# A change to a kernel

A Trainium2 kernel in raw Bass. Each change is traced through the code before it is run; then its result is given, and at the end why.

## The inputs

From the reference program:

~~~python
kernel_name = 'mk_conv_attn_hybrid_d2_conv_nchw256_r2_8558f2'
~~~

The reference program's inputs, by name, type and shape:

~~~text
x: float32 [8, 128, 32, 32]
L0_conv_dw_w: float32 [128, 1, 3, 3]
L0_conv_dw_b: float32 [128]
L0_conv_om_w: float32 [216, 128]
L0_conv_om_b: float32 [216]
L0_conv_vp_w: float32 [128, 128]
L0_conv_vp_b: float32 [128]
L0_conv_op_w: float32 [128, 128]
L1_attn_Wq: float32 [128, 256]
L1_attn_bq: float32 [256]
L1_attn_Wk: float32 [128, 256]
L1_attn_bk: float32 [256]
L1_attn_Wv: float32 [128, 128]
L1_attn_bv: float32 [128]
L1_attn_Wo: float32 [128, 128]
L1_attn_bo: float32 [128]
L1_attn_rel_bias: float32 [8, 65]
L1_attn_ln1_g: float32 [128]
L1_attn_ln1_b: float32 [128]
L1_attn_W_lin: float32 [128, 128]
L1_attn_b_lin: float32 [128]
L1_attn_ln2_g: float32 [128]
L1_attn_ln2_b: float32 [128]
L1_ffn_Wr: float32 [128, 8]
L1_ffn_br: float32 [8]
L1_ffn_ln_g: float32 [8, 128]
L1_ffn_ln_b: float32 [8, 128]
L1_ffn_W1: float32 [8, 128, 512]
L1_ffn_b1: float32 [8, 512]
L1_ffn_W2: float32 [8, 512, 128]
L1_ffn_b2: float32 [8, 128]
~~~

## The kernel

This version passes the check below. Parts that the changes do not touch are left out, as marked.

~~~python
from contextlib import ExitStack
import concourse.bass as bass
from concourse import mybir
ALU = mybir.AluOpType
ACT = mybir.ActivationFunctionType
AX = mybir.AxisListType
F32 = mybir.dt.float32
I32 = mybir.dt.int32
BF16 = mybir.dt.bfloat16
U32 = mybir.dt.uint32
P = 128
IMAGES, SIDE = 8, 32
PIX = SIDE * SIDE
TOK = IMAGES * PIX
CH = 512
HALF = SIDE // 2
NCH = TOK // CH
TPC = CH // P
GROUPS, CG, K = 8, 16, 9
GK = GROUPS * K
WIN5 = 25
PAD3, PAD5 = SIDE + 2, SIDE + 4
HEADS, DK, DV = 8, 32, 16
REACH = 32
QB = 32
QW = QB + 2 * REACH
UB = 4
EXPERTS, HID = 8, 512
HC = HID // P
NEG = -1e9
REGION = TOK + P
BLOCKS = 2 * TOK // P + EXPERTS
# ... lines 33 to 35 left out
ROW = P + 4
NBX = 8
EPS = 1e-5
def sb(nc, st, name, shape, dt=F32):
    return st.enter_context(nc.sbuf_tensor(name, shape, dt))
def ps(nc, st, name, shape=(P, CH), dt=F32):
    return st.enter_context(nc.psum_tensor(name, list(shape), dt))
def sem(nc, st, name):
    return st.enter_context(nc.semaphore(name))
def front(nc, d, X, VP, OM, flag):
    with ExitStack() as st:
        ident = sb(nc, st, "f_ident", [P, P])
# ... lines 48 to 69 left out
        PT = 3
# ... lines 71 to 78 left out
        cleared = sem(nc, st, "f_cleared")
# ... lines 80 to 90 left out
        biased = sem(nc, st, "f_biased")
# ... lines 92 to 99 left out
        with nc.Block() as block:
# ... lines 101 to 139 left out
            def _(dve):
# ... lines 141 to 144 left out
                for n in range(IMAGES):
                    dve.wait_ge(x_in[n // 2], 32)
                    for h in range(2):
                        last = dve.bn_stats(stats[:, n, h, :], X[:, n * PIX + h * CH:n * PIX + (h + 1) * CH])
                    last.then_inc(folded, 1)
                for n in range(IMAGES):
                    dve.wait_ge(folded, n + 1)
                    last = dve.bn_aggr(mv[:, n, :], stats[:, n, :, :])
# ... lines 153 to 167 left out
                def taps(n, j):
# ... lines 169 to 171 left out
                    for k in range(PT, K):
                        for h in range(2):
                            out = omin[j][:, h * CH:(h + 1) * CH].rearrange("p (a b) -> p a b", a=HALF)
                            src = xnp[j][:, k // 3 + h * HALF:k // 3 + (h + 1) * HALF, k % 3:k % 3 + SIDE]
                            if k == PT:
                                dve.wait_ge(dw_done, n * 2 + h + 1)
                                before = p_dw[h][:].rearrange("p (a b) -> p a b", a=HALF)
                            else:
                                dve.wait_ge(tap_done, n * TD + 2 * (k - PT - 1) + h + 1)
                                before = out
# ... lines 182 to 207 left out
            def _(pe):
# ... lines 209 to 217 left out
                def offsets(n, j):
                    if not isinstance(n, int) or n:
                        pe.wait_ge(om_out, n * 4)
                    for q in range(4):
                        pe.wait_ge(tap_done, n * TD + (TD - 1 + q // 2))
                        for t in range(2):
                            last = pe.matmul(p_om[q][:, t * 3 * GK:(t + 1) * 3 * GK],
# ... lines 225 to 227 left out
                def image(n, j):
# ... lines 229 to 235 left out
                    for h in range(2):
                        if not isinstance(n, int) or n:
                            pe.wait_ge(tap_done, n * TD - TD + h + 1)
                        for k in range(PT):
                            last = pe.matmul(p_dw[h][:], diag[k][:],
# ... lines 241 to 250 left out
def sample_fast(nc, d, X, VP, OM):
    ROWS = 3 * GROUPS * 5
    pool_taps = (1, 5, 8, 12, 15, 19, 22)
    dve_taps = [t for t in range(WIN5) if t not in pool_taps]
    TAPS = dict(a=dve_taps[1::2], b=dve_taps[0::2], c=pool_taps)
    kind = {t: k for k in TAPS for t in TAPS[k]}
# ... lines 257 to 261 left out
    with ExitStack() as st:
        ident = sb(nc, st, "s_ident", [P, P], BF16)
# ... lines 264 to 267 left out
        MY = sb(nc, st, "s_MY", [P, 3, TPC, GK])
        PR = sb(nc, st, "s_PR", [P, 3, 3, TPC, GK])
# ... lines 270 to 277 left out
        NB = 5
# ... lines 279 to 284 left out
        cleared = sem(nc, st, "s_cleared")
# ... lines 286 to 317 left out
        with nc.Block() as block:
# ... lines 319 to 325 left out
            def _(pool):
# ... lines 327 to 329 left out
                def chunk(c, j, n):
                    for t in range(WIN5):
                        if kind[t] == "b" and t != TAPS["b"][0]:
                            b = TAPS["b"].index(t)
                            pool.wait_ge(mul, c * ND + dve_taps.index(t) + 1)
                            if b == 1:
                                if not known(c) or c >= 2:
                                    pool.wait_ge(outp, c - 1)
                                before = prod_b[0][:]
                            else:
                                pool.wait_ge(summed, c * (NBT - 1) + b - 1)
                                before = acc[j][:]
# ... lines 342 to 405 left out
            def _(dve):
                flat = "p r t k -> p r (t k)"
                WEIGHT_STEPS = 17
                def weights(c, k):
# ... lines 410 to 421 left out
                    elif k < 6:
                        if k == 3:
                            dve.wait_ge(step, b + 3)
                        for r, q, op in (((0, 2, ALU.max), (1, 2, ALU.max)), ((2, 2, ALU.max), (0, 0, ALU.min)),
                                         ((1, 0, ALU.min), (2, 0, ALU.min)))[k - 3]:
                            ins = dve.scalar_tensor_tensor(PR[:, r, q], ox, 0.0, MY[:, r], op, ALU.mult)
# ... lines 428 to 459 left out
                def multiply(c, n, h, t):
# ... lines 461 to 473 left out
                    dve.tensor_tensor(out[:].rearrange("p (a b) -> p a b", a=HALF),
                                      p_bc[t % NB][:].rearrange("p (a b) -> p a b", a=HALF),
                                      window(n, h, t), ALU.mult).then_inc(mul, 1)
# ... lines 477 to 503 left out
            def _(pe):
                pe.wait_ge(cast, 2)
                def turn(c, r):
                    if r == 0:
                        pe.wait_ge(low, c + 1)
                    if not known(c) or c * 3 + r:
                        pe.wait_ge(stored, c * 3 + r)
                    for q in range(2 * r, min(2 * r + 2, 5)):
                        for t in range(TPC):
                            last = pe.transpose(p_tr[0:ROWS, q % 2, t * P:(t + 1) * P],
                                                parts[:, t, q].rearrange("p a b -> p (a b)"), ident[:])
                    last.then_inc(turned, 1)
# ... lines 516 to 567 left out
def sample_general(nc, d, X, VP, OM, flag):
    TPI = PIX // P
    with ExitStack() as st:
        ident = sb(nc, st, "g_ident", [P, P])
# ... lines 572 to 579 left out
        AGT = sb(nc, st, "g_AGT", [P, TPI, P])
        VC = sb(nc, st, "g_VC", [P, PIX])
        VT = sb(nc, st, "g_VT", [P, TPI, P])
        S = sb(nc, st, "g_S", [P, P])
        ST = sb(nc, st, "g_ST", [P, P])
        p_tr = [ps(nc, st, f"g_ptr{i}") for i in range(2)]
        p_s = ps(nc, st, "g_ps", (P, P))
# ... lines 587 to 605 left out
        with nc.Block() as block:
            @block.sync
            def _(sp):
                far = sp.value_load(flag[0:1, 0:1])
                with sp.If(far > 0):
                    for n in range(IMAGES):
                        sp.dma_start(X[:, n * PIX:(n + 1) * PIX], d["x"][n]).then_inc(w_in, 16)
                    for dst, src in ((ident, "c_ident"), (opT, "op_wT"), (pix, "c_pixel"), (kern, "c_kernel"),
                                     (line, "c_line")):
                        sp.dma_start(dst[:], d[src]).then_inc(w_in, 16)
                sp.nop()
            @block.vector
            def _(dve):
                far = dve.value_load(flag[0:1, 0:1])
                with dve.If(far > 0):
                    dve.wait_ge(w_in, 16 * (IMAGES + 5))
                    with dve.Fori(0, IMAGES) as n:
# ... lines 623 to 626 left out
                        with dve.Fori(0, TPI) as t:
# ... lines 628 to 641 left out
                            dve.tensor_tensor(
                                W[0][:], W[0][:], OM[:, bass.ds(c, 1), 2 * GK:3 * GK]
                                .rearrange("p o k -> p k o").to_broadcast([P, GK, SIDE]),
                                ALU.mult).then_inc(part, 1)
                            with dve.Fori(0, GROUPS) as g:
                                cg = c * GROUPS + g
                                dve.wait_ge(turned, cg * 2)
                                for k in range(K):
# ... lines 650 to 654 left out
                                    dve.tensor_tensor(out, wy, wx, ALU.mult).then_inc(part, 1)
# ... lines 656 to 662 left out
                            dve.tensor_copy(S[:], p_s[:]).then_inc(sout, 1)
# ... lines 664 to 670 left out
            def _(act):
                far = act.value_load(flag[0:1, 0:1])
                with act.If(far > 0):
                    with act.Fori(0, IMAGES) as n:
                        for h in range(2):
                            act.wait_ge(vturn, n + 1)
                            act.activation(VT[:, h * 4:h * 4 + 4].rearrange("p m c -> p (m c)"), p_tr[h][:],
                                           ACT.Copy).then_inc(vout, 1)
                        with act.Fori(0, TPI) as t:
# ... lines 680 to 686 left out
                            with act.Fori(0, GROUPS) as g:
                                cg = c * GROUPS + g
                                act.wait_ge(applied, cg)
                                for h in range(2):
                                    act.wait_ge(turned, cg * 2 + h + 1)
                                    act.activation(AGT[:, h * 4:h * 4 + 4].rearrange("p m c -> p (m c)"),
                                                   p_tr[h][:], ACT.Copy).then_inc(moved, 1)
                act.nop()
            @block.tensor
            def _(pe):
                far = pe.value_load(flag[0:1, 0:1])
                with pe.If(far > 0):
                    pe.wait_ge(w_in, 16 * (IMAGES + 5))
                    with pe.Fori(0, IMAGES) as n:
                        pe.wait_ge(image, n + 1)
                        pe.wait_ge(moved, n * (TPI * (2 + 2 * GROUPS)))
                        for m in range(TPI):
                            last = pe.transpose(p_tr[m // 4][:, (m % 4) * P:(m % 4 + 1) * P],
                                                VC[:, m * P:(m + 1) * P], ident[:])
                        last.then_inc(vturn, 1)
                        with pe.Fori(0, TPI) as t:
                            c = n * TPI + t
                            with pe.Fori(0, GROUPS) as g:
# ... lines 710 to 713 left out
                                for m in range(TPI):
                                    last = pe.transpose(p_tr[m // 4][:, (m % 4) * P:(m % 4 + 1) * P],
                                                        AG[:, m * P:(m + 1) * P], ident[:])
                                    if m % 4 == 3:
                                        last.then_inc(turned, 1)
                                pe.wait_ge(moved, c * (2 + 2 * GROUPS) + 2 + 2 * g + 2)
                                for m in range(TPI):
                                    last = pe.matmul(p_s[:, bass.ds(g * CG, CG)], AGT[:, m, :],
                                                     VT[:, m, bass.ds(g * CG, CG)],
                                                     start=(m == 0), stop=(m == TPI - 1))
                                last.then_inc(applied, 1)
                            pe.wait_ge(sout, c + 1)
                            pe.transpose(p_st[:], S[:], ident[:]).then_inc(sturn, 1)
# ... lines 727 to 746 left out
        self.ident = sb(nc, st, "k_ident", [P, P])
        self.eps = sb(nc, st, "k_eps", [P, 1])
def token_norm(nc, d, X, XA, const):
    LAGS = 1
    with ExitStack() as st:
        center, ones, eps = const.center, const.ones, const.eps
        sq = [sb(nc, st, f"n_sq{k}", [P, CH]) for k in range(4)]
        p_c = [ps(nc, st, f"n_pc{k}") for k in range(4)]
        p_v = [ps(nc, st, f"n_pv{k}") for k in range(4)]
        w_in = sem(nc, st, "n_w_in")
        cleared = sem(nc, st, "n_cleared")
# ... lines 758 to 762 left out
        with nc.Block() as block:
            @block.sync
            def _(sp):
                for dst, src in ((center, "c_center"), (ones, "c_ones"), (const.ident, "c_ident")):
                    sp.dma_start(dst[:], d[src]).then_inc(w_in, 16)
            @block.gpsimd
            def _(pool):
                nc.gpsimd.memset(eps[:], EPS).then_inc(cleared, 1)
                nc.gpsimd.memset(XA[:, :, 0:REACH], 0.0).then_inc(cleared, 1)
                nc.gpsimd.memset(XA[:, :, REACH + PIX:], 0.0).then_inc(cleared, 1)
# ... lines 773 to 787 left out
            def _(act):
                act.preload_act_table_set("natural_log_exp_and_others")
                act.wait_ge(cleared, 3)
                def step(s, k, h):
# ... lines 792 to 796 left out
                    if within(s - 1):
                        b = (k - 1) % 4
                        act.wait_ge(varied, s)
                        act.activation(sq[b][:], p_v[b][:], ACT.Ln, bias=eps[:]).then_inc(inverted, 1)
# ... lines 801 to 804 left out
            def _(dve):
                with dve.Fori(0, NCH // 4) as i:
                    for k in range(4):
                        c = i * 4 + k
                        dve.wait_ge(inverted, c * 2 + 2)
                        off = REACH + (k % 2) * CH
                        dve.tensor_tensor(XA[:, bass.ds(i * 2 + k // 2, 1), off:off + CH]
                                          .rearrange("p o w -> p (o w)"), p_c[k][:], sq[k][:],
                                          ALU.mult).then_inc(written, 1)
def attention(nc, d, XA, const):
    PADA = PIX + 2 * REACH
    VW = DV + 1
    NU = TOK // (UB * QB)
# ... lines 818 to 824 stand in the diff
        wq = sb(nc, st, "a_wq", [P, 2, P])
        wk = sb(nc, st, "a_wk", [P, 2, P])
        wv = sb(nc, st, "a_wv", [P, P])
        wo = sb(nc, st, "a_wo", [P, P])
        bq = sb(nc, st, "a_bq", [P, 2])
# ... lines 830 to 838 stand in the diff
        PT = [sb(nc, st, f"a_PT{b}", [QW, NT, P]) for b in range(2)]
        nm = sb(nc, st, "a_nm", [P, 2, NT])
# ... lines 841 to 851 stand in the diff
        cleared = sem(nc, st, "a_cleared")
        staged = sem(nc, st, "a_staged")
        made = sem(nc, st, "a_made")
        act_took = sem(nc, st, "a_act_took")
        dve_took = sem(nc, st, "a_dve_took")
        scored = sem(nc, st, "a_scored")
        biased = sem(nc, st, "a_biased")
        maxed = sem(nc, st, "a_maxed")
        powered = sem(nc, st, "a_powered")
        turned = sem(nc, st, "a_turned")
        pt_dve = sem(nc, st, "a_pt_dve")
        pt_act = sem(nc, st, "a_pt_act")
        mixed = sem(nc, st, "a_mixed")
        scaled = sem(nc, st, "a_scaled")
        oturned = sem(nc, st, "a_oturned")
        ostored = sem(nc, st, "a_ostored")
        NW = 8
        LEAD = [(0, "q", 0, 0), (0, "q", 1, 0), (0, "k", 0, 0), (0, "k", 1, 0), (0, "v", 0, 0), (0, "v", 1, 0),
                (0, "v", 2, 0), (0, "v", 3, 0), (0, "k", 0, 1), (0, "k", 1, 1)]
        def plan(s):
            known = isinstance(s, int)
            ahead, keys, out = not known or s + 1 < NS, not known or s + 2 < NS, not known or s > 0
            return ([(0, "q", m, s + 1) for m in range(2)] * ahead + [(1, "k", m, s + 2) for m in range(2)] * keys
                    + [(2, "v", m, s + 1) for m in range(2)] * ahead + [(2, "o", 0, s - 1)] * out
                    + [(3, "v", m, s + 1) for m in range(2, 4)] * ahead)
        PER = len(plan(1))
        FIRST = len(LEAD) + len(plan(0))
        def start(s):
            if not isinstance(s, int) or 0 < s <= NS - 2:
                return s * PER + (FIRST - PER), s * (PER - 2) + (FIRST - 4 - (PER - 2)), s * 2 + 2
            kinds = [x[1] for x in LEAD + [y for h in range(s) for y in plan(h)]]
            return len(kinds), len(kinds) - kinds.count("q"), kinds.count("q")
        def numbered(s, unit=None):
            lead = isinstance(s, int) and s < 0
            items = LEAD if lead else plan(s)
            n0, d0, a0 = (0, 0, 0) if lead else start(s)
            if lead:
                before = []
            elif isinstance(s, int) and s == 0:
                before = [x[1] for x in LEAD]
            else:
                prev = plan(s - 1)
                before = [x[1] for x in prev] if len(prev) >= 3 else [x[1] for x in plan(s - 2) + prev]
            kinds = before + [x[1] for x in items]
            listed = []
            for i, item in enumerate(items):
                bank = (n0 + i) % 3 if isinstance(n0, int) else (FIRST + i) % 3
                here = [x[1] for x in items[:i]]
                at = len(before) + i - 3
                need = None
                if at >= 0:
                    q = kinds[at] == "q"
                    tail = kinds[at + 1:len(before) + i]
                    back = tail.count("q") if q else len(tail) - tail.count("q")
                    now = (a0 + here.count("q")) if q else (d0 + len(here) - here.count("q"))
                    need = (act_took if q else dve_took, now - back)
                if unit is None or item[0] == unit:
                    listed.append((item, n0 + i, bank, need))
            return listed
        def halves(eng, body):
            for s in range(2):
                body(s, s)
            with eng.Fori(0, (NS - 4) // 4) as i:
                for k in range(4):
                    body(i * 4 + (k + 2), (k + 2) % 4, i * 2 + (k + 2) // 2)
            for s in range(NS - 2, NS):
                body(s, s % 4)
        with nc.Block() as block:
            @block.sync
            def _(sp):
                for dst, src in ((wq, "wq"), (wk, "wk"), (wv, "wv"), (wo, "wo"), (bq, "bq"),
                                 (bk, "bk"), (bo, "bo")):
# ... lines 924 to 961 stand in the diff
                        pe.wait_ge(*need)
                    out = p_m[bank]
                    if kind in "qk":
                        w = wq if kind == "q" else wk
                        n, h = (img[kind] if img else (s // 2, s % 2))
                        src = XA[:, bass.ds(n, 1), REACH + h * CH:REACH + (h + 1) * CH] \
                            .rearrange("p o w -> p (o w)")
                        last = pe.matmul(out[:], w[:, m, :], src, start=True, stop=True)
                    elif kind == "v":
                        pe.wait_ge(staged, s + 1)
                        j = img["ring"] if img else s % 2
                        for b in range(UB):
                            at = (m * UB + b) * QB
                            last = pe.matmul(out[0:QW, b * P:(b + 1) * P], XS[j][:, at:at + QW], wv[:],
                                             start=True, stop=True)
                    else:
                        pe.wait_ge(ostored, (s + 1) * US)
                        j = (img["ring"] if img else s % 2)
                        last = pe.matmul(out[:], wo[:], OT[j][:], start=True, stop=True)
                    last.then_inc(made, 1)
                def scores(t, place, u, lead):
                    j, kj, hf = place % 2, (place // 2) % 2, place % 2
# ... lines 984 to 999 stand in the diff
                        for k in range(NT // 2):
                            o = b * (NT // 2) + k
# ... lines 1002 to 1008 stand in the diff
                    pe.wait_ge(pt_dve, t + 1)
                    pe.wait_ge(pt_act, t + 1)
                    if not isinstance(t, int) or t:
                        pe.wait_ge(scaled, t * 2)
                        pe.wait_ge(ostored, t)
                    for o in range(HEADS):
# ... lines 1015 to 1021 stand in the diff
                    pe.wait_ge(scaled, t * 2 + 2)
                    if not isinstance(t, int) or t:
                        pe.wait_ge(ostored, t)
                    pe.transpose(p_o[:, HEADS * VW:HEADS * VW + P], O[u % 2][:], ident[:])\
                      .then_inc(oturned, 1)
                for x in numbered(-1):
                    product(*x)
                scores(0, 0, 0, (2, 8))
                def body(s, place, n=None):
                    loop = n is not None
                    known = isinstance(s, int)
                    if loop:
                        img = dict(q=(n + (place % 2), (place + 1) % 2), k=(n + 1, place % 2))
                    for u in range(US):
                        t = s * US + u
                        if not known or t + 1 < NU:
                            nxt = (u + 1) // US
                            lead = None
                            if nxt:
                                _, dn, an = start(s)
                                lead = (an + 2, dn + (2 if not known or s + 2 < NS else 0))
                            scores(t + 1, (place + nxt) % 4, (u + 1) % US, lead)
                        if not known or t >= 2:
                            turn_out(t - 2, u)
                        due = numbered(s, u)
                        for k, x in enumerate(due):
                            if k == 1:
                                turn(t, u)
                            if loop:
                                ring = (place + 1) % 2
                                product(*x, img=dict(img, ring=ring))
                            else:
                                product(*x)
                        if len(due) < 2:
                            turn(t, u)
                        if not known or t >= 1:
                            if u == 1:
                                pe.wait_ge(dve_took, start(s)[1])
                            mix(t - 1, place if u else (place - 1) % 4, (u - 1) % US)
                halves(pe, body)
                turn_out(NU - 2, US)
                mix(NU - 1, (NS - 1) % 4, US - 1)
                turn_out(NU - 1, US + 1)
                n_all = start(NS)
                product((0, "o", 0, NS - 1), n_all[0], n_all[0] % 3, (dve_took, n_all[1]))
# ... lines 1067 to 1082 stand in the diff
                        act.activation(E[u % 2][:, o, :], E[u % 2][:, o, :], ACT.Exp,
                                       bias=nm[:, u % 2, o:o + 1]).then_inc(powered, 1)
                def copy_pt(t, u):
# ... lines 1086 to 1092 stand in the diff
                                   p_o[:, HEADS * VW:HEADS * VW + P], ACT.Copy).then_inc(ostored, 1)
                for x in numbered(-1):
                    if x[0][1] == "q":
                        take(*x, 0)
                exps(0, 0)
                def body(s, place, n=None):
                    known = isinstance(s, int)
                    for u in range(US):
                        t = s * US + u
                        if not known or t >= 2:
                            copy_out(t - 2, place if u >= 2 else (place - 1) % 4, (u - 2) % US)
                        for x in numbered(s, u):
                            if x[0][1] == "q":
                                take(*x, (place + 1) % 2)
                        if not known or t + 1 < NU:
                            exps(t + 1, u + 1)
                        copy_pt(t, u)
                halves(act, body)
                copy_out(NU - 2, (NS - 1) % 4, US - 2)
                copy_out(NU - 1, (NS - 1) % 4, US - 1)
# ... lines 1113 to 1119 stand in the diff
                def take(item, number, bank, need, ring, kj, kh, n, h):
                    _, kind, m, s = item
                    dve.wait_ge(made, number + 1)
                    if kind == "k":
                        at = REACH + kh * CH
                        dve.tensor_scalar(KT[kj][:, m, at:at + CH], p_m[bank][:], bk[:, m:m + 1], None,
                                          ALU.add).then_inc(dve_took, 1)
                    elif kind == "v":
                        dve.tensor_tensor(V[ring][:, m * UB:(m + 1) * UB, :, 0:DV],
                                          p_m[bank][0:QW].rearrange("p (b h w) -> p b h w", b=UB, h=HEADS),
                                          bv[0:QW].rearrange("p (o h w) -> p o h w", o=1, h=HEADS)
                                          .to_broadcast([QW, UB, HEADS, DV]), ALU.add).then_inc(dve_took, 1)
                    else:
                        cols = XA[:, bass.ds(n, 1), REACH + h * CH:REACH + (h + 1) * CH] \
                            .rearrange("p o w -> p (o w)")
                        dve.scalar_tensor_tensor(cols, p_m[bank][:], bo[:], cols, ALU.add, ALU.add)\
                           .then_inc(dve_took, 1)
                def soft(t, place, u):
                    which = 0 if (place % 2, u) == (0, 0) else 2 if (place % 2, u) == (1, US - 1) else 1
                    dve.wait_ge(scored, t + 1)
# ... lines 1140 to 1148 stand in the diff
                       .then_inc(maxed, 1)
                def copy_pt(t, u):
# ... lines 1151 to 1157 stand in the diff
                        dve.wait_ge(oturned, t - 1)
                    po = p_o[:, 0:HEADS * VW].rearrange("p (h w) -> p h w", h=HEADS)
                    dve.reciprocal(rsum[:, u % 2, :], po[:, :, DV]).then_inc(scaled, 1)
                    dve.wait_ge(scaled, t * 2 + 1)
                    dve.tensor_tensor(O[u % 2][:].rearrange("p (h w) -> p h w", h=HEADS), po[:, :, 0:DV],
                                      rsum[:, u % 2, :].rearrange("p (h o) -> p h o", o=1)
                                      .to_broadcast([P, HEADS, DV]), ALU.mult).then_inc(scaled, 1)
                stage(0, 0, 0, 0)
                for x in numbered(-1):
                    if x[0][1] != "q":
                        take(*x, 0, 0, x[0][3], 0, 0)
                stage(1, 1, 0, 1)
                dve.wait_ge(masked, 5)
                soft(0, 0, 0)
                def body(s, place, n=None):
                    known = isinstance(s, int)
                    n_ = s // 2 if known else n
                    for u in range(US):
                        t = s * US + u
                        if not known or t + 1 < NU:
                            soft(t + 1, (place + (u + 1) // US) % 4, (u + 1) % US)
                        for x in numbered(s, u):
                            if x[0][1] != "q":
                                take(*x, (place + 1) % 2, (place // 2 + 1) % 2, place % 2,
                                     n_ if place % 2 else n_ - 1, (place + 1) % 2)
                        copy_pt(t, u)
                        if not known or t >= 1:
                            scale(t - 1, u - 1)
                        if u == US - 1 and (not known or s + 2 < NS):
                            stage(s + 2, place % 2, n_ + 1, place % 2)
                halves(dve, body)
                scale(NU - 1, US - 1)
                n_all = start(NS)
                take((0, "o", 0, NS - 1), n_all[0], n_all[0] % 3, None, 0, 0, 0, IMAGES - 1, 1)
def feed_forward(nc, d, X, XA, const):
    LAGS = 4
    with ExitStack() as st:
        center, ones, eps = const.center, const.ones, const.eps
        lin = sb(nc, st, "l_lin", [P, P])
        vec = sb(nc, st, "l_vec", [P, 5])
        g1, b1, bl, g2, b2 = (vec[:, k:k + 1] for k in range(5))
        blin = sb(nc, st, "l_blin", [P, 1])
        sq1 = [sb(nc, st, f"l_sq1{k}", [P, CH]) for k in range(2)]
        sq2 = [sb(nc, st, f"l_sq2{k}", [P, CH]) for k in range(2)]
# ... lines 1202 to 1204 left out
        p_c1 = [ps(nc, st, f"l_pc1{k}") for k in range(2)]
        p_c2 = [ps(nc, st, f"l_pc2{k}") for k in range(2)]
        p_v1 = ps(nc, st, "l_pv1")
        p_v2 = ps(nc, st, "l_pv2")
        p_l = ps(nc, st, "l_pl")
# ... lines 1210 to 1218 left out
        with nc.Block() as block:
            @block.sync
            def _(sp):
                for dst, src in ((lin, "w_lin"), (vec, "mid_vec")):
                    sp.dma_start(dst[:], d[src]).then_inc(w_in, 16)
            @block.tensor
            def _(pe):
# ... lines 1226 to 1228 left out
                def step(s, k, h):
# ... lines 1230 to 1255 left out
                    if within(c):
                        if some(c, 2):
                            pe.wait_ge(scaled[0], c - 1)
                        pe.matmul(p_c1[k][:], center[:],
                                  XA[:, bass.ds(h, 1), REACH + k * CH:REACH + (k + 1) * CH]
# ... lines 1261 to 1264 left out
            def _(act):
                act.preload_act_table_set("natural_log_exp_and_others")
                act.wait_ge(w_in, 32)
                def invert(c, which, p_v, sq):
                    act.wait_ge(varied[which], c + 1)
                    act.activation(sq[:], p_v[:], ACT.Ln, bias=eps[:]).then_inc(inverted[which], 1)
                    act.wait_ge(inverted[which], c * 2 + 1)
                    act.activation(sq[:], sq[:], ACT.Exp, scale=-0.5).then_inc(inverted[which], 1)
                def square(c, which, p_c, sq):
                    act.wait_ge(centered[which], c + 1)
                    if some(c, 2):
                        act.wait_ge(scaled[which], c - 1)
                    act.activation(sq[:], p_c[:], ACT.Square).then_inc(squared[which], 1)
                def step(s, k, h):
# ... lines 1279 to 1283 left out
                    if within(c):
# ... lines 1285 to 1289 left out
                        act.activation(y[k][:], p_l[:], ACT.Relu, bias=blin[:]).then_inc(clipped, 1)
# ... lines 1291 to 1296 left out
            def _(dve):
# ... lines 1298 to 1300 left out
                def step(s, k, h):
# ... lines 1302 to 1315 left out
                    if within(c):
# ... lines 1317 to 1319 left out
                        dve.scalar_tensor_tensor(xs[1 - k][:], p_c1[1 - k][:], g1, sq1[1 - k][:],
                                                 ALU.mult, ALU.mult).then_inc(scaled[0], 1)
                skewed(dve, NCH, LAGS, step, 2, LAGS + 2)
def dispatch(nc, d, X, const, ew, table, slots):
    LAGS = 4
    NT = 2 * TPC
    GRP = NCH // 2
    NR = 21
    with ExitStack() as st:
        center, ones, ident, eps = const.center, const.ones, const.ident, const.eps
# ... lines 1330 to 1338 left out
        blk = sb(nc, st, "m_blk", [P, BLOCKS])
# ... lines 1340 to 1346 left out
        LT = sb(nc, st, "m_LT", [P, NT, EXPERTS])
# ... lines 1348 to 1354 left out
        both = sb(nc, st, "m_both", [P, NT, EXPERTS])
        cnt = sb(nc, st, "m_cnt", [P, 2, NT, EXPERTS])
        scan = [sb(nc, st, f"m_scan{k}", [P, NT, EXPERTS]) for k in range(2)]
        at = sb(nc, st, "m_at", [P, NT, EXPERTS])
# ... lines 1359 to 1372 left out
        p_t = ps(nc, st, "m_pt")
# ... lines 1374 to 1376 left out
        cleared = sem(nc, st, "m_cleared")
# ... lines 1378 to 1394 left out
        with nc.Block() as block:
            @block.sync
            def _(sp):
                for dst, src in ((wr, "wr"), (upper, "c_upper"), (full, "c_full"), (num, "c_number"), (region, "c_region"),
                                 (dest, "c_dest"), (pad, "c_pad"), (part, "c_partition"), (blk, "c_block"),
                                 (spare, "c_spare")):
                    sp.dma_start(dst[:], d[src]).then_inc(w_in, 16)
                sp.dma_start(br[:], d["br"].partition_broadcast(P)).then_inc(w_in, 16)
                for dst, src in ((ew.w1, "w1"), (ew.w2, "w2"), (ew.lng, "ln_g"),
                                 (ew.lnb, "ln_b"), (ew.b1, "b1")):
                    sp.dma_start(dst[:], d[src]).then_inc(ew_in, 16)
# ... lines 1406 to 1408 left out
            def _(pool):
                nc.gpsimd.memset(total[:], 0.0).then_inc(cleared, 1)
                for h in range(2):
                    for c in range(2):
                        nc.gpsimd.memset(pay[c][h][:, :, P:ROW], 0.0).then_inc(cleared, 1)
                tick = sb(nc, st, "m_tick", [1, 2])
                nc.gpsimd.memset(tick[:], 0.0).then_inc(cleared, 1)
                pool.wait_ge(cleared, 6)
# ... lines 1417 to 1439 left out
            def _(pe):
                def step(s, place, h):
                    k = place % 2
                    c = s - 4
                    if within(c):
# ... lines 1445 to 1447 left out
                        for t in range(TPC):
                            last = pe.transpose(p_t[:, t * P:(t + 1) * P], xn[k][:, t * P:(t + 1) * P],
                                                ident[:])
                        last.then_inc(turned, 1)
# ... lines 1452 to 1459 left out
                    if within(c):
# ... lines 1461 to 1471 left out
                        for t in range(TPC):
                            o = (k * TPC + t) * EXPERTS
                            last = pe.matmul(p_r[:, o:o + EXPERTS], y[k][:, t * P:(t + 1) * P], wr[:],
                                             start=True, stop=True)
                        last.then_inc(judged, 1)
# ... lines 1477 to 1498 left out
                for e in range(EXPERTS):
                    for q in range(HC):
                        last = pe.matmul(p_c1[0][:, e * HC + q:e * HC + q + 1], ew.w1[:, e, q * P:(q + 1) * P],
                                         ew.lnb[:, e:e + 1], start=True, stop=True)
                last.then_inc(counted, 1)
            @block.scalar
            def _(act):
                act.preload_act_table_set("natural_log_exp_and_others")
                act.wait_ge(cleared, 6)
                def invert(c, which, p_v, sq):
                    act.wait_ge(varied[which], c + 1)
                    act.activation(sq[:], p_v[:], ACT.Ln, bias=eps[:]).then_inc(inverted[which], 1)
                    act.wait_ge(inverted[which], c * 2 + 1)
                    act.activation(sq[:], sq[:], ACT.Exp, scale=-0.5).then_inc(inverted[which], 1)
                def square(c, which, p_c, sq):
                    act.wait_ge(centered[which], c + 1)
                    if some(c, 2):
                        act.wait_ge(scaled[which], c - 1)
                    act.activation(sq[:], p_c[:], ACT.Square).then_inc(squared[which], 1)
                def step(s, place, h):
                    k = place % 2
                    c = s - 4
                    if within(c):
                        if k == 0:
                            act.wait_ge(tops, h - 1)
                            act.activation(ex[:], dif[:], ACT.Exp).then_inc(power, 1)
                            if some(c, 4):
                                act.wait_ge(sent[place // 2], (h - 2 - place // 2) * (16 * NT))
# ... lines 1527 to 1541 left out
            def _(dve):
# ... lines 1543 to 1547 left out
                def choose(g):
# ... lines 1549 to 1551 left out
                    for t in range(NT):
                        ins = dve.max(top[:, t, :], LT[:, t, :])
# ... lines 1554 to 1556 left out
                    for t in range(NT):
                        ins = dve.max_index(idx[:, t, :], top[:, t, :], LT[:, t, :])
# ... lines 1559 to 1682 left out
def experts(nc, const, ew, table, slots, picks):
    with ExitStack() as st:
        ident, w1, w2, b1, b2 = const.ident, ew.w1, ew.w2, ew.b1, ew.b2
        rows = [sb(nc, st, f"e_rows{j}", [P, ROW]) for j in range(NBX)]
# ... lines 1687 to 1693 left out
        p_t = [ps(nc, st, f"e_pt{j}") for j in range(2)]
# ... lines 1695 to 1704 left out
        biased = sem(nc, st, "e_biased")
        weighted = sem(nc, st, "e_weighted")
        cleared = sem(nc, st, "e_cleared")
        ticked = sem(nc, st, "e_ticked")
        with nc.Block() as block:
# ... lines 1710 to 1738 left out
            def _(pe):
# ... lines 1740 to 1747 left out
                def turn_h(b, j):
                    pe.wait_ge(up_out, b + 1)
                    for q in range(HC):
                        last = pe.transpose(p_t[j % 2][:, q * P:(q + 1) * P], hp[j % 2][:, q * P:(q + 1) * P],
                                            ident[:])
                    last.then_inc(h_turned, 1)
                def second(b, j):
# ... lines 1755 to 1758 left out
                    for q in range(HC):
                        last = pe.matmul(p_y[j % 2][:, 0:P], hT[j % 2][:, q, :],
# ... lines 1761 to 1777 left out
            def _(act):
# ... lines 1779 to 1782 left out
                def gelus(b, j):
                    e = act.value_load(table[0:1, 1, bass.ds(b, 1)], min_val=0, max_val=EXPERTS - 1)
                    act.wait_ge(h_turned, b + 1)
                    for q in range(HC):
                        ins = act.activation(hT[j % 2][:, q, :], p_t[j % 2][:, q * P:(q + 1) * P], ACT.Gelu,
                                             bias=b1[:, bass.ds(e, 1), q:q + 1].rearrange("p o h -> p (o h)"))
# ... lines 1789 to 1826 left out
def combine(nc, const, ew, X, picks, out):
    NB = 3
    with ExitStack() as st:
        y = [[sb(nc, st, f"c_y{c}{j}", [P, TPC, P]) for j in range(NB)] for c in range(2)]
        o = [sb(nc, st, f"c_o{j}", [P, CH]) for j in range(NB)]
        p_t = [ps(nc, st, f"c_pt{j}") for j in range(NB)]
        y_in, stored, base = ew.loaded[:NB], ew.loaded[NB:2 * NB], 16 * (BLOCKS // NBX)
        both = sem(nc, st, "c_both")
        turned = sem(nc, st, "c_turned")
        added = sem(nc, st, "c_added")
        with nc.Block() as block:
# ... lines 1838 to 1861 left out
            def _(pe):
                for c in range(NCH):
# ... lines 1864 to 1867 left out
                    for t in range(TPC):
                        last = pe.transpose(p_t[j][:, t * P:(t + 1) * P], y[0][j][:, t, :], const.ident[:])
# ... lines 1870 to 1878 left out
def program(nc, d, out, dbg=None):
    with ExitStack() as st:
        X = sb(nc, st, "X", [P, TOK])
# ... lines 1882 to 1977 left out
~~~

## The check

Each version is built for the chip and then run in the instruction-level simulator with its race detector on. The run must end, and the outputs must be finite and agree with the reference within bounds. A version can fail by a data race, a semaphore race, a deadlock, NaN or inf, wrong values, a read of memory that it has not written, or a refusal by the build. The simulator fills memory that was never written with NaN and refuses most reads of bytes that still belong to an earlier tile.

## Change 1, to the kernel above

~~~diff
--- before.py
+++ after.py
@@ -818,7 +818,7 @@
     NS = 2 * IMAGES
     US = NU // NS
     NB = US * UB
-    NT = 2 * UB
+    NT = HEADS
     ROWS = CH + 2 * REACH
     with ExitStack() as st:
         ident = const.ident
@@ -830,9 +830,9 @@
         bk = sb(nc, st, "a_bk", [P, 2])
         bv = sb(nc, st, "a_bv", [P, P])
         bo = sb(nc, st, "a_bo", [P, 1])
-        bias = [sb(nc, st, f"a_bias{v}", [P, UB, 2, QW]) for v in range(3)]
+        bias = [sb(nc, st, f"a_bias{v}", [P, 4, 2, QW]) for v in range(3)]
         XS = [sb(nc, st, f"a_XS{j}", [P, ROWS]) for j in range(2)]
-        Q = [sb(nc, st, f"a_Q{j}", [P, 2, NB, 4, QB]) for j in range(2)]
+        Q = [sb(nc, st, f"a_Q{j}", [P, 2, CH]) for j in range(2)]
         KT = [sb(nc, st, f"a_KT{j}", [P, 2, PADA]) for j in range(2)]
         V = [sb(nc, st, f"a_V{j}", [QW, NB, HEADS, VW]) for j in range(2)]
         E = [sb(nc, st, f"a_E{b}", [P, NT, QW]) for b in range(2)]
@@ -841,11 +841,11 @@
         rsum = sb(nc, st, "a_rsum", [P, 2, HEADS])
         O = [sb(nc, st, f"a_O{b}", [P, P]) for b in range(2)]
         OT = [sb(nc, st, f"a_OT{j}", [P, CH]) for j in range(2)]
-        p_s = ps(nc, st, "a_ps", (P, 2, CH))
-        p_t = ps(nc, st, "a_pt", (P, 2, NT // 2, P))
+        p_s = ps(nc, st, "a_ps", (P, 4, CH))
+        p_t = p_s[:, :, 2 * QW:2 * QW + 2 * P]
         p_m = [ps(nc, st, f"a_pm{k}") for k in range(3)]
         p_o = ps(nc, st, "a_po")
-        toeplitz = nc.dram_tensor("toeplitz", [4, QB, 2, QW], F32, kind="Internal").ap()
+        toeplitz = nc.dram_tensor("toeplitz", [QB, 4, 2, QW], F32, kind="Internal").ap()
         w_in = sem(nc, st, "a_w_in")
         rel_in = sem(nc, st, "a_rel_in")
         masked = sem(nc, st, "a_masked")
@@ -924,38 +924,36 @@
                     sp.dma_start(dst[:], d[src]).then_inc(w_in, 16)
                 sp.dma_start(bv[:], d["bv"].partition_broadcast(P)).then_inc(w_in, 16)
                 sp.wait_ge(masked, 1)
-                flat = [[QB * 2 * QW, 4], [2 * QW + 1, QB], [1, 2 * REACH + 1]]
-                sp.dma_start(toeplitz.rearrange("r i h w -> (r i) (h w)"),
-                             bias[1][:, 0].rearrange("p h w -> p (h w)")).then_inc(rel_in, 16)
+                flat = [[8 * QW + 1, QB], [2 * QW, 4], [1, 2 * REACH + 1]]
+                sp.dma_start(toeplitz.rearrange("i r h w -> i (r h w)"),
+                             bias[1][0:QB].rearrange("p r h w -> p (r h w)")).then_inc(rel_in, 16)
                 sp.wait_ge(rel_in, 16)
                 for hh in range(2):
                     dst = bass.AP(toeplitz.tensor, hh * QW, flat)
                     src = bass.AP(d["rel_bias"].tensor, hh * 4 * (2 * REACH + 1),
-                                  [[2 * REACH + 1, 4], [0, QB], [1, 2 * REACH + 1]])
+                                  [[0, QB], [2 * REACH + 1, 4], [1, 2 * REACH + 1]])
                     sp.dma_start(dst, src).then_inc(rel_in, 16)
                 sp.wait_ge(rel_in, 48)
                 for c in range(UB):
-                    sp.dma_start(bias[1][:, c].rearrange("p h w -> p (h w)"),
-                                 toeplitz.rearrange("r i h w -> (r i) (h w)")).then_inc(rel_in, 16)
+                    sp.dma_start(bias[1][c * QB:(c + 1) * QB].rearrange("p r h w -> p (r h w)"),
+                                 toeplitz.rearrange("i r h w -> i (r h w)")).then_inc(rel_in, 16)
             @block.gpsimd
             def _(pool):
-                nc.gpsimd.memset(bias[1][:, 0], NEG).then_inc(masked, 1)
-                nc.gpsimd.memset(Q[0][:], 0.0).then_inc(cleared, 1)
+                nc.gpsimd.memset(bias[1][0:QB], NEG).then_inc(masked, 1)
                 for j in range(2):
                     nc.gpsimd.memset(KT[j][:, :, 0:REACH], 0.0).then_inc(cleared, 1)
                     nc.gpsimd.memset(KT[j][:, :, REACH + PIX:], 0.0).then_inc(cleared, 1)
                     nc.gpsimd.memset(V[j][:, :, :, DV:VW], 1.0).then_inc(cleared, 1)
-                nc.gpsimd.memset(Q[1][:], 0.0).then_inc(cleared, 1)
                 pool.wait_ge(rel_in, 16 * (3 + UB))
                 for v in (0, 2):
                     nc.gpsimd.tensor_copy(bias[v][:], bias[1][:]).then_inc(masked, 1)
                 pool.wait_ge(masked, 3)
-                nc.gpsimd.memset(bias[0][:, 0, :, 0:REACH], NEG).then_inc(masked, 1)
-                nc.gpsimd.memset(bias[2][:, UB - 1, :, QW - REACH:], NEG).then_inc(masked, 1)
+                nc.gpsimd.memset(bias[0][0:QB, :, :, 0:REACH], NEG).then_inc(masked, 1)
+                nc.gpsimd.memset(bias[2][(UB - 1) * QB:, :, :, QW - REACH:], NEG).then_inc(masked, 1)
             @block.tensor
             def _(pe):
                 pe.wait_ge(w_in, 16 * NW)
-                pe.wait_ge(cleared, 8)
+                pe.wait_ge(cleared, 6)
                 def product(item, number, bank, need, img=None):
                     _, kind, m, s = item
                     if need is not None:
@@ -984,16 +982,18 @@
                     if lead:
                         pe.wait_ge(act_took, lead[0])
                         pe.wait_ge(dve_took, lead[1])
+                    taken = t if isinstance(t, int) else pe.snap(t)
+                    pe.wait_ge(cleared, 6)
                     if not isinstance(t, int) or t:
-                        pe.wait_ge(biased, t)
-                    for c in range(UB):
-                        for hh in range(2):
-                            blk = u * UB + c
-                            at = hf * CH + blk * QB
-                            o = c * 2 + hh
-                            last = pe.matmul(p_s[:, o // 4, (o % 4) * QW:(o % 4 + 1) * QW],
-                                             Q[j][:, hh, blk].rearrange("p r q -> p (r q)"),
-                                             KT[kj][:, hh, at:at + QW], start=True, stop=True)
+                        pe.wait_ge(biased, taken)
+                    for hh in range(2):
+                        for c in range(UB):
+                            for r in range(4):
+                                rows, blk = slice(r * DK, (r + 1) * DK), u * UB + c
+                                at = hf * CH + blk * QB
+                                last = pe.matmul(p_s[c * QB:(c + 1) * QB, r, hh * QW:(hh + 1) * QW],
+                                                 Q[j][rows, hh, blk * QB:(blk + 1) * QB],
+                                                 KT[kj][rows, hh, at:at + QW], start=True, stop=True)
                     last.then_inc(scored, 1)
                 def turn(t, u):
                     for b in range(2):
@@ -1002,7 +1002,8 @@
                             pe.wait_ge(powered, t * NT + o + 1)
                             if k == 0 and (not isinstance(t, int) or t):
                                 pe.wait_ge((pt_dve, pt_act)[b], t)
-                            last = pe.transpose(p_t[0:QW, b, k, :], E[u % 2][:, o, :], ident[:])
+                            last = pe.transpose(p_t[0:QW, o // 2, (o % 2) * P:(o % 2 + 1) * P],
+                                                E[u % 2][:, o, :], ident[:])
                         last.then_inc(turned, 1)
                 def mix(t, place, u):
                     j = place % 2
@@ -1015,7 +1016,7 @@
                         for c in range(UB):
                             hh, r = o // 4, o % 4
                             last = pe.matmul(p_o[c * QB:(c + 1) * QB, o * VW:(o + 1) * VW],
-                                             PT[u % 2][:, c * 2 + hh, r * QB:(r + 1) * QB],
+                                             PT[u % 2][:, r * 2 + hh, c * QB:(c + 1) * QB],
                                              V[j][:, u * UB + c, o, :], start=True, stop=True)
                     last.then_inc(mixed, 1)
                 def turn_out(t, u):
@@ -1067,16 +1068,12 @@
             @block.scalar
             def _(act):
                 act.wait_ge(w_in, 16 * NW)
-                act.wait_ge(cleared, 8)
+                act.wait_ge(cleared, 6)
                 def take(item, number, bank, need, ring):
                     m = item[2]
                     act.wait_ge(made, number + 1)
-                    for r in range(4):
-                        rows = slice(r * QB, (r + 1) * QB)
-                        ins = act.activation(Q[ring][rows, m, :, r, :],
-                                             p_m[bank][rows].rearrange("p (b q) -> p b q", q=QB),
-                                             ACT.Identity, bias=bq[rows, m:m + 1])
-                    ins.then_inc(act_took, 1)
+                    act.activation(Q[ring][:, m, :], p_m[bank][:], ACT.Identity, bias=bq[:, m:m + 1])\
+                       .then_inc(act_took, 1)
                 def exps(t, u):
                     act.wait_ge(maxed, t + 1)
                     for o in range(NT):
@@ -1086,7 +1083,8 @@
                     act.wait_ge(turned, t * 2 + 2)
                     if not isinstance(t, int) or t >= 2:
                         act.wait_ge(mixed, t - 1)
-                    act.activation(PT[u % 2][:, NT // 2:, :], p_t[0:QW, 1], ACT.Copy).then_inc(pt_act, 1)
+                    act.activation(PT[u % 2][:, NT // 2:, :].rearrange("p (r h) q -> p r (h q)", h=2),
+                                   p_t[0:QW, 2:4], ACT.Copy).then_inc(pt_act, 1)
                 def copy_out(t, place, u):
                     act.wait_ge(oturned, t + 1)
                     act.activation(OT[place % 2][:, u * P:(u + 1) * P],
@@ -1113,7 +1111,7 @@
             @block.vector
             def _(dve):
                 dve.wait_ge(w_in, 16 * NW)
-                dve.wait_ge(cleared, 8)
+                dve.wait_ge(cleared, 6)
                 def stage(s, ring, n, h):
                     dve.tensor_copy(XS[ring][:], XA[:, bass.ds(n, 1), h * CH:h * CH + ROWS]
                                     .rearrange("p o w -> p (o w)")).then_inc(staged, 1)
@@ -1140,9 +1138,9 @@
                     if not isinstance(t, int) or t >= 2:
                         dve.wait_ge(turned, (t - 1) * 2)
                     dve.scalar_tensor_tensor(
-                        E[u % 2][:].rearrange("p (b o) w -> p b (o w)", b=2),
-                        p_s[:, :, 0:NT // 2 * QW], float(DK) ** -0.5,
-                        bias[which][:].rearrange("p (b c) h w -> p b (c h w)", b=2), ALU.mult, ALU.add)\
+                        E[u % 2][:].rearrange("p (r h) w -> p r (h w)", h=2),
+                        p_s[:, :, 0:2 * QW], float(DK) ** -0.5,
+                        bias[which][:].rearrange("p r h w -> p r (h w)"), ALU.mult, ALU.add)\
                        .then_inc(biased, 1)
                     dve.wait_ge(biased, t + 1)
                     dve.tensor_reduce(nm[:, u % 2, :], E[u % 2][:], AX.X, ALU.max, negate=True)\
@@ -1151,7 +1149,8 @@
                     dve.wait_ge(turned, t * 2 + 1)
                     if not isinstance(t, int) or t >= 2:
                         dve.wait_ge(mixed, t - 1)
-                    dve.tensor_copy(PT[u % 2][:, 0:NT // 2, :], p_t[0:QW, 0]).then_inc(pt_dve, 1)
+                    dve.tensor_copy(PT[u % 2][:, 0:NT // 2, :].rearrange("p (r h) q -> p r (h q)", h=2),
+                                    p_t[0:QW, 0:2]).then_inc(pt_dve, 1)
                 def scale(t, u):
                     dve.wait_ge(mixed, t + 1)
                     if not isinstance(t, int) or t >= 2:
~~~

### Trace

1. The hunks, in order.
 - Constants: `NT = HEADS`, still 8.
 - Buffers: `bias` becomes [P,4,2,96] and `Q` becomes dense [P,2,512].
 - PSUM: `p_s` grows to (P,4,512). `p_t` becomes the view `p_s[:, :, 192:448]`. `toeplitz` becomes [32,4,2,96].
 - Sync: the bias DMAs are reshaped. Pool: the Q memsets go, and the mask memsets now cover partition ranges.
 - All `cleared` waits go from 8 to 6. `scores` gains a snap and a `cleared` wait and now issues 32 small matmuls.
 - `turn`, `mix`, `take`, both `copy_pt` and `soft` are re-indexed.

2. Space. Before, `p_s` held 2 banks, `p_t` 2, `p_m` 3 and `p_o` 1, which is 8. Now `p_s` holds 4, and with 3 and 1 the sum is again 8. In a bank, columns 0..191 are scores and 192..447 are transposes, under 512. In SBUF, `Q` shrinks from 2·4·4·32 elements to 2·512, and `bias` stays at 768 floats per partition. Nothing grows.

3. Do the clearing counts match? The loop over j does three memsets twice, which is 6, and all waits say 6. `masked` gets 1 + 2 + 2 = 5, and `dve.wait_ge(masked, 5)` stands. Q needs no zeros now: `take` writes all of `Q[ring][:, m, :]` for m = 0 and 1 before `act_took` reaches 2, which the lead wait of `scores(0, 0, 0, (2, 8))` demands.

4. Bias layout. The row pitch of `toeplitz` is 8·96 = 768, and `flat` steps 769 for i, 192 for r and 1 for x. Element (i, r, hh, i+x) is at 769i + 192r + 96hh + x; the largest i+x is 31+64 = 95, inside the window. The source offset hh·4·65 + r·65 is head hh·4+r. The stored block comes from `bias[1][0:QB]`, memset before `masked` reaches 1. Waits of 16 and 48 are full sums, and the reload of 4 partition groups brings `rel_in` to 112 = 16·7. The masks for edge blocks hit rows 0..31 and 96..127, which are c = 0 and c = 3. These values agree.

5. Head mapping. Score partition is (c, query), bank r, half hh. `E` row r·2+hh comes from `"p (r h) w -> p r (h w)"`. `turn` sends o to bank o//2 = r, column half o%2 = hh. The copies put banks 0..1 in PT rows 0..3 and banks 2..3 in rows 4..7. `mix` reads `PT[u % 2][:, r * 2 + hh, c * QB:(c + 1) * QB]` with V head hh·4+r. The mapping is consistent, and every score element read by `soft` is written: 4 c, 4 r, 2 hh.

6. Are the small matmuls legal against each other? Operands start at partition 32r and outputs at 32c, so each is the array tile (32r, 32c). The Trainium skill's PSUM page says different row tiles must not touch one bank at once; here row tile r always writes bank r, so they stay apart. All have `start=True`, so clearing bits in a bank loses no sum. The transposes also do not accumulate.

7. Next, the shared banks between engines. The PSUM page of the Trainium skill states that two engines on one bank and quadrant collide even at disjoint columns, reads against reads included. In the earlier layout DVE's scores, DVE's half of `p_t` and ACT's half had separate banks. Now all three share. Does each pair have an order?

8. PE `turn(t)` against DVE `soft(t+1)`, first trip t = 0. PE runs `scores(1)` after `biased` ≥ 1 and increments `scored` to 2. It then issues a product and `turn(0)`, whose waits are `powered` ≥ 1..8 and, as t = 0, nothing on `pt_dve`. `powered` 1..8 come from `exps(0)`, which needs `maxed` ≥ 1 only. DVE's `soft(1)` starts on `scored` ≥ 2 and reads `p_s[:, :, 0:192]`, banks 0..3. No wait in `turn(0)` asks for `biased` ≥ 2. So transposes into bank 0, columns 192..447, and the DVE read of bank 0 are unordered.

9. Does a later trip gain an order? At t = 5, `turn(5)` waits `powered` ≥ 41..48 and `pt_dve`, `pt_act` ≥ 5. `pt_dve` = 5 is signalled by `copy_pt(4)`, which DVE issues before `soft(6)`. `soft(6)` waits `scored` ≥ 7, met by `scores(6)`, which PE issues before `turn(5)`. Its added wait is `turned` ≥ 10, meaning `turn(4)`. Hence `soft(6)` and `turn(5)` both become ready after `scores(6)`, and neither waits for the other. The last pair, `turn(62)` and `soft(63)`, is the same.

10. PE `scores(t+1)` against the copies, t = 5. `scores(6)` waits `biased` ≥ 6, from `soft(5)`. DVE issues `soft(5)` before `copy_pt(4)`. PE's preceding `mix(3)` waits `pt_dve` and `pt_act` ≥ 4, meaning `copy_pt(3)`. So `copy_pt(4)` on DVE (banks 0..1) and on ACT (banks 2..3) may still be reading while `scores(6)` writes all four banks. The lead waits on `act_took` and `dve_took`, used at unit 3 only, do not name the copies.

11. Also ACT `copy_pt(t)` reads banks 2..3 under `turned` ≥ 2t+2, while DVE `soft(t+2)` reads those banks under `scored` ≥ t+3. `scores(t+2)` waits only on `biased`, so this read pair is open too. Partitions 0..95 overlap in every pair.

12. The added lines in `scores`: `taken = ... pe.snap(t)` holds the same number, and `cleared` ≥ 6 was already met. Neither orders banks. No cyclic wait appears, since no wait was added on a later event.

13. Forecast: arithmetic, counts and layout hold; the bank sharing of steps 8 to 11 is open on every unit, with PE transposes against `soft` earliest. A race detector that follows banks should stop there. A remaining chance is that it judges only overlapping bytes or that timing happens to separate the accesses.

Verdict before the run: it fails with a data race (chance of passing: 14 in 100).

### Result

The version failed with a data race.

~~~text
PsumBankConflict: PSUM bank conflict (core 0): PE WRITE(a_ps) and the earlier DVE READ(a_ps) both use PSUM bank 0, partitions 0-31, and nothing orders them: the earlier instruction is DVE instruction #924 and engine PE is only synchronized with DVE instructions through #923.
Prior Instruction I-8809 : DVE TensorScalarPtr wait:S[a_scored]>=2 out=[dt.float32@a_E1_set:[[768, 128], [1, 768]]] in=[dt.float32@a_ps_set:[[2048, 128], [512, 4], [1, 192]], 0.1767766952966369, dt.float32@a_bias1_set:[[768, 128], [1, 768]]] op0=AluOpType.mult reverse0=False op1=AluOpType.add reverse1=False apply_transpose=False is_tensor_scalar_addr=False is_scalar_tensor_tensor=True is_tensor_tensor_scan=False negate_second_output=False  update:S[a_biased]++1
Current Instruction I-4467 :  PE Matmult wait:S[a_powered]>=1 out=[dt.float32@a_ps_set+192:[[2048, 96], [1, 128]]] in=[dt.float32@k_ident_set:[[128, 128], [1, 128]], dt.float32@a_E0_set:[[768, 128], [1, 96]]] start_tensor_calc=True stop_tensor_calc=True is_transpose=True tile_size=(128, 128) tile_position=(0, 0) 
~~~

## Trying a fix

Step 8 found it: PE's `turn(0)` transpose, held only by `a_powered` >= 1, writes bank 0 while DVE #924, the `soft(1)` read behind `a_scored` >= 2, is unordered; PE knows DVE through #923. Steps 10 and 11 name the remaining pairs, which need `pt_dve` and `pt_act` before `scores`.

~~~diff
--- before.py
+++ after.py
@@ -987,4 +987,7 @@
                     if not isinstance(t, int) or t:
                         pe.wait_ge(biased, taken)
+                    if not isinstance(t, int) or t >= 2:
+                        pe.wait_ge(pt_dve, t - 1)
+                        pe.wait_ge(pt_act, t - 1)
                     for hh in range(2):
                         for c in range(UB):
@@ -997,4 +1000,6 @@
                     last.then_inc(scored, 1)
                 def turn(t, u):
+                    if not isinstance(t, int) or t + 1 < NU:
+                        pe.wait_ge(biased, t + 2)
                     for b in range(2):
                         for k in range(NT // 2):
~~~

`turn(t)` now follows `soft(t+1)`, and `scores(t+1)` follows both copies of t-1; through `scored`, `soft(t+1)` also follows ACT's copy. Each awaited event depends only on PE work issued earlier, and the guard omits the nonexistent `soft(64)`, so no cycle appears. The DVE copy touches banks 0 and 1 while PE fills 2 and 3. Remaining risks are register pressure from added wait expressions in the unrolled loop, or a value fault hidden so far. Chance of passing: 84 in 100.

The patched version passed the check.

The run confirms that the three added waits clear the reported conflict and build without deadlock; the patched version was not run on a chip. The patch cures the fault and keeps the shared banks. It gives up the overlap of `turn(t)` with `soft(t+1)`, and of `scores(t+1)` with the copies of t-1. No run tested the `pt_dve` and `pt_act` waits apart from the `biased` wait, so none is proven alone.

## Why change 1 failed

The deciding rule is in the Trainium skill's PSUM page: two engines on one bank and quadrant need an order even at disjoint columns, reads against reads included. Before the change, the scores and the two halves of `p_t` lay in separate banks, so no such wait was needed. A chip would be harmed if the accesses overlap in time: the page reports `PSUM_COLLISION`, status 1004 and wrong data for colliding reads. That was not run.

The trace in hindsight. Step 8 decided it and names the reported pair; step 7 supplied the rule. Step 2 is false at "`Q` shrinks from 2·4·4·32 elements": `NB` is US·UB = 16, so it was 2·16·4·32 = 4096 elements, now 1024. Step 7's "Now all three share" holds only for each half of `p_t` with the scores: DVE's half is in banks 0 and 1 and ACT's half in banks 2 and 3, so the two halves still share no bank. Step 10 is false at "used at unit 3 only": `scores(0, 0, 0, (2, 8))` also passes a lead. Step 11 is false at "waits only on `biased`": it also waits on `cleared` and, at unit 3, on the lead; none orders the copies. The result settles step 13's doubt whether only overlapping bytes count. The failing run stopped before the pairs of steps 9, 10 and 11. In the patched version the `biased` wait in `turn` orders step 9's pair, the copy waits in `scores` order step 10's, and step 11's follows from them through `scored`.

To carry over. When a change packs two PSUM tensors into the same banks, list every pair of accesses by different engines to each bank and quadrant and find an order for each pair, by one wait or by a chain of waits and queue order, because waits written for separate tensors need not order disjoint columns of one bank.
